# A change to a kernel

A Trainium2 kernel in raw Bass. Each change is traced through the code before it is run; then its result is given, and at the end why.

## The inputs

The reference program's inputs, by name, type and shape:

~~~text
x: float32 [8, 64, 256, 256]
L0_conv_weight_real: float32 [64, 64, 32, 32]
L0_conv_weight_imag: float32 [64, 64, 32, 32]
L1_conv_weight: float32 [64, 16, 3, 3]
L1_conv_bias: float32 [64]
L2_conv_kernel: float32 [7, 7]
L3_conv_w_in: float32 [384, 64]
L3_conv_w_dw: float32 [384, 1, 3, 3]
L3_conv_fft_filter: float32 [384, 1, 1, 8, 5]
L3_conv_w_out: float32 [64, 192]
~~~

## The kernel

This version passes the check below. Parts that the changes do not touch are left out, as marked.

~~~python
import numpy as np
import concourse.bass as bass
from concourse import mybir
from contextlib import ExitStack
FP32 = mybir.dt.float32
ALU = mybir.AluOpType
ACT = mybir.ActivationFunctionType
C, H, W = 64, 256, 256
P = 128
GROUPS = 32
MODES = 32
EPS = 1e-5
BANK = 512
CT = 8
# ... lines 15 to 23 left out
    def sbuf(self, name, shape):
        return self.stack.enter_context(self.nc.sbuf_tensor(f"{self.name}_{name}", shape, FP32))
    def psum(self, name, shape):
        return self.stack.enter_context(self.nc.psum_tensor(f"{self.name}_{name}", shape, FP32))
    def sem(self, name):
        return self.stack.enter_context(self.nc.semaphore(f"{self.name}_{name}"))
    def block(self):
        return self.stack.enter_context(self.nc.Block())
def finish_statistics(nc, name, moments, n, averager, stores, weights_dram=None):
    weighted = weights_dram is not None
    parts = weights_dram.shape[1] if weighted else 1
# ... lines 35 to 43 left out
        result = s.sbuf("result", [P, n, 2])
# ... lines 45 to 54 left out
        step = s.sem("step")
# ... lines 56 to 59 left out
        stored = s.sem("stored")
# ... lines 61 to 124 left out
        src = result[0:1, :, :].rearrange("p (b g) k -> p b g k", b=B)
        dst = stats_dram.rearrange("b (g t) k -> t b g k", t=2)
        return [(dst[t:t + 1, b, :, :], src[:, b, :, :]) for t in range(2) for b in range(B)]
    return stores
def spectral_forward(nc, x, consts, moments, modes_in, B):
    K2 = 2 * MODES
    NX = 4
    with Stage(nc, "fwd") as s:
# ... lines 133 to 136 left out
        stats = [s.sbuf(f"stats{i}", [P, CT // 2, 2, 6]) for i in range(2)]
        image_moments = s.sbuf("image_moments", [P, GROUPS, 2])
        rows_ps = [s.psum(f"rows_ps{i}", [P, 2, CT, K2]) for i in range(2)]
        QN = 4
        KQ = MODES // QN
        modes_ps = [s.psum(f"modes_ps{i}", [C, KQ, K2]) for i in range(QN)]
        consts_loaded = s.sem("consts_loaded")
# ... lines 144 to 149 left out
        may_aggregate = s.sem("may_aggregate")
        aggregated = s.sem("aggregated")
# ... lines 152 to 156 left out
            def load(b, t):
                for half in range(2):
                    src = x[b, t * CT:(t + 1) * CT, half * P:(half + 1) * P, :].rearrange("c h w -> h c w")
                    sp.dma_start(x_tile[t % NX][:, half, :, :], src).then_inc(x_loaded[t % NX], 16)
# ... lines 161 to 235 left out
def spectral_mix(nc, w_real, w_imag, stats_dram, modes_in, modes_out, B):
# ... lines 237 to 239 left out
    NB = MC // MB
    with Stage(nc, "mix") as s:
        norm = s.sbuf("norm", [P, B, 2])
        scale = s.sbuf("scale", [P, 2, B])
        shift = s.sbuf("shift", [P, B])
# ... lines 245 to 250 left out
        step = s.sem("step")
# ... lines 252 to 333 left out
def spectral_inverse(nc, x, y, consts, modes_out, moments, B):
    K2 = 2 * MODES
    with Stage(nc, "inv") as s:
# ... lines 337 to 340 left out
        rows = [s.sbuf(f"rows{i}", [P, CT, W]) for i in range(2)]
        stats = [s.sbuf(f"stats{i}", [P, CT // 2, 2, 6]) for i in range(2)]
        image_moments = s.sbuf("image_moments", [P, GROUPS, 2])
        HT = CT // 2
        rows_ps = [s.psum(f"rows_ps{i}", [K2, HT, W]) for i in range(2)]
        y_ps = [s.psum(f"y_ps{i}", [P, 2, W]) for i in range(4)]
        consts_loaded = s.sem("consts_loaded")
# ... lines 348 to 356 left out
        measured = s.sem("measured")
        may_aggregate = s.sem("may_aggregate")
        aggregated = s.sem("aggregated")
        cleared = s.sem("cleared")
# ... lines 361 to 365 left out
        def _(sp):
            sp.dma_start(g_cols[:, :], consts["g_cols"]).then_inc(consts_loaded, 16)
            sp.dma_start(g_rows[:, :, :], consts["g_rows"]).then_inc(consts_loaded, 16)
            def two_images(pair, first=False):
                for i in range(2):
                    sp.wait_ge(modes_used, pair * 2 + i + 1)
                    for top in range(2):
                        for part in range(2):
                            src = modes_out.rearrange("(r b) (x y) o -> r b y x o", r=2, y=MODES)
                            sp.dma_start(modes[i][top * MODES:(top + 1) * MODES, part, :, :],
                                         src[part ^ top, pair * 2 + i]).then_inc(modes_loaded[i], 16)
                    for t in range(NT):
                        n = (i * NT + t) % 4
                        if not first or i * NT + t >= 4:
                            sp.wait_ge(y_stored[n], pair * (32 * NT // 2) + 32 * ((i * NT + t) // 4))
# ... lines 381 to 388 left out
        def _(pool):
            with pool.Fori(0, B // 2) as pair:
                for m in range(2 * NT):
                    i, t = divmod(m, NT)
                    pool.wait_ge(measured, pair * (2 * NT) + m + 1)
                    nc.gpsimd.sem_inc(may_store, 1)
# ... lines 395 to 400 left out
        def _(pe):
            nc.tensor.sem_inc(modes_used, 2)
            pe.wait_ge(consts_loaded, 32)
            pe.wait_ge(cleared, 1)
            with pe.Fori(0, B // 2) as pair:
                for m in range(2 * NT):
                    i, t = divmod(m, NT)
                    if t == 0:
                        pe.wait_ge(modes_ready, pair * 2 + i + 1)
                    for part in range(2):
                        pe.wait_ge(rows_ready, pair * (4 * NT) + 2 * m + part + 1)
# ... lines 412 to 417 left out
                    if t == NT - 1:
                        pe.wait_ge(rows_done, pair * (4 * NT) + 2 * m + 2)
                        nc.tensor.sem_inc(modes_used, 1)
                    for part in range(2):
                        pe.wait_ge(rows_ready, pair * (4 * NT) + 2 * m + part + 3)
                        for j in range(HT // 2):
                            for half in range(2):
                                u = part * HT + j * 2 + half
                                pe.wait_ge(y_added, pair * (16 * NT) + 8 * m + u + 1)
                                c0 = part * HT + 2 * j
# ... lines 428 to 431 left out
        def _(act):
            nc.scalar.sem_inc(rows_ready, 2)
            with act.Fori(0, B // 2) as pair:
                for m in range(2 * NT):
                    i, t = divmod(m, NT)
                    if t == 0:
                        act.wait_ge(modes_loaded[i], pair * 64 + 64)
                        nc.scalar.activation(modes[i][MODES:K2, 1, :, :], modes[i][MODES:K2, 1, :, :],
                                             ACT.Copy, scale=-1.0).then_inc(modes_ready, 1)
                    for part in range(2):
                        act.wait_ge(rows_done, pair * (4 * NT) + 2 * m + part + 1)
# ... lines 443 to 445 left out
        def _(dve):
# ... lines 447 to 449 left out
            last.then_inc(cleared, 1)
            nc.vector.sem_inc(y_added, 4)
            mo = moments[:, :, :].rearrange("p (b i g) k -> p b i g k", b=B // 2, i=2)
            with dve.Fori(0, B // 2) as pair:
                for m in range(2 * NT):
                    i, t = divmod(m, NT)
                    n = m % 4
                    dve.wait_ge(x_loaded[n], pair * (32 * NT // 2) + 32 * (m // 4) + 32)
                    for j in range(CT // 2):
                        for half in range(2):
                            u = 2 * j + half
                            here = x_tile[n][:, half, 2 * j:2 * j + 2, :]
                            dve.wait_ge(y_done, pair * (16 * NT) + 8 * m + u + 1)
                            nc.vector.tensor_tensor(here, y_ps[u % 4][:, :, :], here, ALU.add).then_inc(y_added, 1)
                            if u >= 1:
                                pj, ph = divmod(u - 1, 2)
                                dve.wait_ge(y_added, pair * (16 * NT) + 8 * m + u + 4)
                                nc.vector.bn_stats(stats[m % 2][:, pj, ph, :],
                                                   x_tile[n][:, ph, 2 * pj:2 * pj + 2, :])
                    dve.wait_ge(y_added, pair * (16 * NT) + 8 * m + 8 + 4)
                    nc.vector.bn_stats(stats[m % 2][:, CT // 2 - 1, 1, :],
                                       x_tile[n][:, 1, CT - 2:CT, :]).then_inc(measured, 1)
                    dve.wait_ge(measured, pair * (2 * NT) + m + 1)
                    nc.vector.sem_inc(may_aggregate, 1)
                    for j in range(CT // 2):
                        last = nc.vector.bn_aggr(image_moments[:, t * CT // 2 + j, :], stats[m % 2][:, j, :, :])
                    if t == NT - 1:
                        last.then_inc(aggregated, 1)
                        dve.wait_ge(aggregated, pair * 2 + i + 1)
                        nc.vector.tensor_copy(mo[:, pair, i, :, :], image_moments[:, :, :])
def constants():
    k = np.arange(MODES)
    h = np.arange(H)
    ang = 2 * np.pi * np.outer(h, k) / H
    root = np.sqrt(float(H))
    cos, sin = np.cos(ang) / root, np.sin(ang) / root
    double = np.where(k == 0, 1.0, 2.0)
    f_rows = np.concatenate([cos, -sin], 1).reshape(2, P, 2 * MODES).transpose(1, 0, 2)
    f_cols = np.stack([np.concatenate([cos, -sin], 1), np.concatenate([sin, cos], 1)], 1)
    f_cols = f_cols.reshape(2, P, 2, 2 * MODES).transpose(1, 0, 2, 3)
    g_cols = np.concatenate([(cos * double).T, -(sin * double).T], 0)
    g_rows = np.concatenate([cos.T, -sin.T], 0).reshape(2 * MODES, 2, P)
    zeros = P - 2 * MODES
    g_cols = np.pad(g_cols, ((0, zeros), (0, 0)))
    g_rows = np.pad(g_rows, ((0, zeros), (0, 0), (0, 0)))
    out = {"f_rows": f_rows, "f_cols": f_cols, "g_cols": g_cols, "g_rows": g_rows,
           "average_all": np.full((P, P), 1.0 / P)}
    return {n: np.ascontiguousarray(v, dtype=np.float32) for n, v in out.items()}
# ... lines 498 to 651 stand in the diff
                nc.gpsimd.memset(normed[i][:, :, :], 0.0).then_inc(cleared, 1)
        @block.scalar
# ... lines 654 to 744 stand in the diff
KR = KS // 2
def half_layout_stores(stats_dram, B):
    def stores(result):
        pairs = []
        for q in range(2):
            src = result[64 * q:64 * q + 1, :, :].rearrange("p (b t d) k -> p b t d k", b=B, d=2)
            dst = stats_dram.rearrange("b (t q d e) k -> q e b t d k", q=2, d=2, e=2)
            pairs += [(dst[q:q + 1, e, b, :, :, :], src[:, b, :, :, :]) for e in range(2) for b in range(B)]
        return pairs
    return stores
def depthwise_mish(nc, x, y, consts, kernel_all, kernel_halo, stats_dram, moments, B):
    NS = 4
    NV = H // 64
    HB = 64
    TAPS_LOADED = 16 * 2 * KS * 2
    TILES = 4
    CAP = float(np.exp(20.0))
    with Stage(nc, "dw") as s:
        x_tile = [s.sbuf(f"x{i}", [P, NV, 4, W]) for i in range(NS)]
        norm = [s.sbuf(f"norm{i}", [P, 4, 2]) for i in range(NS)]
        padded = [s.sbuf(f"padded{i}", [P, NV, 4, W + 2 * KR]) for i in range(2)]
        edge = [s.sbuf(f"edge{i}", [P, NV, 4, W]) for i in range(2)]
        band = s.sbuf("band", [P, KS, HB])
        band_edge = s.sbuf("band_edge", [P, HB])
# ... lines 769 to 773 left out
        stats = s.sbuf("stats", [P, 2, NV, 6])
        image_moments = s.sbuf("image_moments", [P, 2 * NT, 2])
        ps = [s.psum(f"ps{v}", [P, 2, 2, W]) for v in range(NV)]
        consts_loaded = s.sem("consts_loaded")
        cleared = s.sem("cleared")
        bands_ready = s.sem("bands_ready")
        step = s.sem("step")
# ... lines 781 to 785 left out
        may_multiply = s.sem("may_multiply")
        may_gate = s.sem("may_gate")
        may_aggregate = s.sem("may_aggregate")
# ... lines 789 to 796 left out
        measured = s.sem("measured")
        aggregated = s.sem("aggregated")
# ... lines 799 to 810 left out
        def _(sp):
            for dst, src in ((k_all[:, :], kernel_all), (place[:, :, :], consts["place"]),
                             (place_halo[:, :, :], consts["place_halo"]), (k_halo[:, :], kernel_halo)):
                sp.dma_start(dst, src).then_inc(consts_loaded, 16)
            def load(b, t, first=False):
                n = t % NS
                if not first:
                    sp.wait_ge(y_stored[n], b * (YL * NT // NS) + YL * (t // NS))
                for q in range(2):
                    hp = slice(HB * q, HB * q + HB)
                    for v in range(NV):
                        sp.dma_start(x_tile[n][hp, v, :, :], set_of(x, b, t, q, v)).then_inc(x_loaded[n], 16)
                    c0 = t * CT + 4 * q
                    sp.dma_start(norm[n][hp, :, :], stats_dram[b, c0:c0 + 4, :].partition_broadcast(HB)
                                 ).then_inc(x_loaded[n], 16)
            AHEAD = NS - 1
            for t in range(AHEAD):
                load(0, t, True)
            def image(b, first, last):
                for t in range(NT):
                    sp.wait_ge(summed, (b * NT + t + 1) * NV + NV)
                    for q in range(2):
                        for v in range(NV):
                            sp.dma_start(set_of(y, b, t, q, v), x_tile[t % NS][HB * q:HB * q + HB, v, :, :]
                                         ).then_inc(y_stored[t % NS], 16)
                    nt = t + AHEAD
                    if nt < NT:
                        load(b, nt, first and nt < NS)
                    elif not last:
                        load(b + 1, nt - NT)
# ... lines 841 to 844 left out
        def _(pool):
            for i in range(2):
                nc.gpsimd.memset(padded[i][:, :, :, :], 0.0)
                nc.gpsimd.memset(edge[i][:, :, :, :], 0.0).then_inc(cleared, 1)
            pool.wait_ge(cleared, 2)
            with pool.Fori(0, B) as b:
                for t in range(NT):
                    i = t % 2
                    pool.wait_ge(normalised, b * NT + t + 1)
                    nc.gpsimd.sem_inc(may_copy, 1)
                    for q in range(2):
                        for kw in range(KS):
                            p0 = HB * q + KR * kw
# ... lines 858 to 865 left out
        def _(act):
            act.wait_ge(cleared, 2)
            def normalise(b, t):
                i, n = t % 2, t % NS
                act.wait_ge(x_loaded[n], b * (XL * NT // NS) + XL * (t // NS) + XL)
                act.wait_ge(conv_done, (b * NT + t + 1) * (NV * TILES))
                nc.scalar.sem_inc(may_normalise, 1)
                nc.scalar.activation(padded[i][:, :, 0:2, KR:KR + W], x_tile[n][:, :, 0:2, :],
                                     ACT.Identity, scale=norm[n][:, 0, 0:1], bias=norm[n][:, 0, 1:2])
                for q in range(2):
                    own, other = slice(HB * q, HB * q + HB), slice(HB - HB * q, P - HB * q)
# ... lines 877 to 880 left out
            def image(b, first, last):
                for t in range(NT):
                    if t < NT - 1:
                        normalise(b, t + 1)
                    elif not last:
                        normalise(b + 1, 0)
                    for h in range(2):
                        for v in range(2 * h, 2 * h + 2):
                            at = (b * NT + t) * NV + v
                            act.wait_ge(conv_done, (at + 1) * TILES + 2 * NV * TILES)
                            act.wait_ge(summed, at + 1)
                            nc.scalar.sem_inc(may_gate, 1)
                            nc.scalar.activation(gate[h][:, v % 2, :, :], ps[v][:, :, :, :].rearrange("p d c w -> p (d c) w"),
                                                 ACT.Exp).then_inc(exp_ready, 1)
                        half = (b * NT + t) * 2 + h
                        act.wait_ge(cap_ready, 2 * half + 2)
                        nc.scalar.activation(gate[h][:, :, :, :], gate[h][:, :, :, :], ACT.Ln, bias=1.0).then_inc(log_ready, 1)
                        act.wait_ge(log_ready, half + 1)
                        nc.scalar.activation(gate[h][:, :, :, :], gate[h][:, :, :, :], ACT.Tanh).then_inc(tanh_ready, 1)
            images(act, image)
        @block.tensor
        def _(pe):
            nc.tensor.sem_inc(conv_done, 2 * NV * TILES)
            pe.wait_ge(bands_ready, 1)
            with pe.Fori(0, B) as b:
                for t in range(NT):
# ... lines 907 to 909 left out
                    for v in range(NV):
                        pe.wait_ge(product_ready, (b * NT + t) * NV + v + 1)
                        nc.tensor.sem_inc(may_multiply, 1)
                        for kw in range(KS + 1):
                            for q in range(2):
                                for d in range(2):
                                    rows = slice(HB * q, HB * q + HB)
                                    out = HB * (q if d == 0 else 1 - q)
                                    dst = ps[v][out:out + HB, d, :, :]
# ... lines 919 to 980 left out
    src, dst = (np.arange(P) % 64)[:, None], np.arange(64)[None, :]
# ... lines 982 to 984 left out
        for kw in range(KS):
# ... lines 986 to 996 left out
    for first in (0, 32, 64, 96):
        k_halo[first:first + KR * KS] = np.repeat(turned.T, KR, axis=0)
    return np.ascontiguousarray(k_all), k_halo
PATCH = 8
CIN = 384
def patch_filter_block(nc, x, y, consts, w_in, w_dw, filt, w_out, stats_dram, B):
    S = H // PATCH
    NB = 4
    HW_ = W // 2
    PX = PATCH * PATCH
    NJ = 4
    CTS = CIN // P
    PTS = CTS - 1
    TAPS = 9
    CHAIN = TAPS - 1
    HR = PATCH // 2
    NX = 2
    with Stage(nc, "l3") as s:
        x_in = [s.sbuf(f"x_in{i}", [P, PATCH, HW_]) for i in range(NX)]
        x_res = s.sbuf("x_res", [P, PATCH // 2, W])
        normed = s.sbuf("normed", [P, 2 * NJ * 2, PATCH, PATCH])
# ... lines 1018 to 1024 left out
        norm = s.sbuf("norm", [P, B, 2])
# ... lines 1026 to 1040 left out
        consts_loaded = s.sem("consts_loaded")
# ... lines 1042 to 1046 left out
        normed_ready = s.sem("normed_ready")
# ... lines 1048 to 1077 left out
            def image(b, first, last):
                def ahead(q, i, lead):
                    if isinstance(q, int) and q + lead >= S:
                        return None if last else (b + 1, q + lead - S, (i + lead) % NB)
                    return b, q + lead, (i + lead) % NB
                def strip(q, i):
                    before = None if first and isinstance(q, int) and q == 0 else (b, q - 1, (i - 1) % NB)
                    step(before, (b, q, i), ahead(q, i, 2), ahead(q, i, 3))
                if first:
                    for i in range(NB):
                        strip(i, i)
                with eng.Fori(1 if first else 0, S // NB - 1) as j:
                    for i in range(NB):
                        strip(j * NB + i, i)
                for i in range(NB):
                    strip(S - NB + i, i)
                if last:
                    step((b, S - 1, NB - 1), None, None, None)
# ... lines 1096 to 1133 left out
            def store(b, q):
                for e in range(2):
                    sp.dma_start(rows_of(y, b, q, e), x_res[e * C:(e + 1) * C, :, :]).then_inc(y_stored, 16)
# ... lines 1137 to 1159 left out
            def image(b, last):
                tail = 2 * NB
                with sp.Fori(0, (S - tail) // NB) as j:
                    for i in range(NB):
                        step(b, j * NB + i, i, last)
                for q in range(S - tail, S):
                    step(b, q, q % NB, last)
# ... lines 1167 to 1327 left out
        def _(act):
# ... lines 1329 to 1400 left out
            def base(strip, h):
# ... lines 1402 to 1407 left out
                nc.scalar.activation(acc[h][:, :, :], grid[i][:, PTS, h * HR + kh:h * HR + kh + HR, kw:kw + W], ACT.Identity,
                                     scale=w_dw_s[:, PTS, TAPS - 1:TAPS], bias=zero[:, 0, :]).then_inc(base_ready, 1)
# ... lines 1410 to 1421 left out
            def step(ended, conv, made, begun):
# ... lines 1423 to 1455 left out
        def _(dve):
            dve.wait_ge(consts_loaded, 16 * NCONSTS)
# ... lines 1458 to 1465 left out
            def scale(strip, k):
# ... lines 1467 to 1472 left out
            def gate(strip, ct):
                q, i = number(strip), strip[2]
                for a in range(2):
                    here = gated[i % 2][ct][:, a, :, :]
# ... lines 1477 to 1479 left out
            def tap(strip, h, t):
                a, i = number(strip), strip[2]
                kh, kw = divmod(t, 3)
                if t == 0:
                    dve.wait_ge(base_ready, 2 * a + h + 1)
                else:
                    dve.wait_ge(chain, (2 * a + h) * CHAIN + t)
                nc.vector.scalar_tensor_tensor(acc[h][:, :, :], grid[i][:, PTS, h * HR + kh:h * HR + kh + HR, kw:kw + W],
                                               w_dw_s[:, PTS, t:t + 1], acc[h][:, :, :], ALU.mult, ALU.add
                                               ).then_inc(chain, 1)
# ... lines 1490 to 1495 left out
            def add_x(strip):
# ... lines 1497 to 1499 left out
                nc.vector.sem_inc(may_start, 1)
                nc.vector.tensor_tensor(x_res[:, :, :], ps_conv[:, :, 0, :], x_res[:, :, :], ALU.add
                                        ).then_inc(y_ready, 1)
            def step(ended, conv, made, begun):
# ... lines 1504 to 1530 left out
def patch_constants():
# ... lines 1532 to 1534 left out
    for kx, ky in [(kx, ky) for ky in range(n // 2 + 1) for kx in range(n)]:
        own = ky in (0, n // 2)
# ... lines 1537 to 1554 left out
def projection_layouts(w_in, w_dw, filt, w_out):
# ... lines 1556 to 1559 left out
    first = np.tile(w_out.T[0:P].reshape(4, 32, C).transpose(1, 0, 2), (4, 1, 1))
    w_out = np.concatenate([first, np.tile(w_out.T[P:CIN // 2], (2, 1))[:, None, :]], 1)
    return w_in, w_dw, filt, np.ascontiguousarray(w_out)
def build(nc, B, x, w_real, w_imag, dil_taps, dil_bias, kernel_all, kernel_halo, w_in, w_dw, filt, w_out, consts, y):
# ... lines 1564 to 1567 left out
    stats = [scratch(f"norm{i}", [B, C, 2]) for i in range(4)]
    modes_mixed = scratch("modes_mixed", [2 * B, MODES * MODES, C])
    with Stage(nc, "layer0a") as s:
        moments = s.sbuf("moments", [P, B * GROUPS, 2])
        modes_in = s.sbuf("modes_in", [P, MODES, MODES, 2 * B])
        spectral_forward(nc, x, consts, moments, modes_in, B)
        finish_statistics(nc, "norm0", moments, B * GROUPS, consts["average_all"], row_layout_stores(stats[0], B))
        spectral_mix(nc, w_real, w_imag, stats[0], modes_in, modes_mixed, B)
    with Stage(nc, "layer0b") as s:
        moments = s.sbuf("moments", [P, B * GROUPS, 2])
        spectral_inverse(nc, x, x1, consts, modes_mixed, moments, B)
        finish_statistics(nc, "norm1", moments, B * GROUPS, consts["average_all"], row_layout_stores(stats[1], B))
    with Stage(nc, "layer1") as s:
        moments = s.sbuf("moments", [P, NPARTS, B * len(DILATIONS), 2])
        dilated_conv(nc, x1, x2, dil_taps, dil_bias, stats[1], consts["slot_masks"], moments, B)
        finish_statistics(nc, "norm2", moments, B * len(DILATIONS), consts["sum_pairs"],
                          channel_layout_stores(stats[2], B), consts["part_weights"])
    with Stage(nc, "layer2") as s:
        moments = s.sbuf("moments", [P, B * 2 * NT, 2])
        depthwise_mish(nc, x2, x3, consts, kernel_all, kernel_halo, stats[2], moments, B)
        finish_statistics(nc, "norm3", moments, B * 2 * NT, consts["average_halves"], half_layout_stores(stats[3], B))
    patch_filter_block(nc, x3, y, consts, w_in, w_dw, filt, w_out, stats[3], B)
def kernel(x, L0_conv_weight_real, L0_conv_weight_imag, L1_conv_weight, L1_conv_bias, L2_conv_kernel,
           L3_conv_w_in, L3_conv_w_dw, L3_conv_fft_filter, L3_conv_w_out):
    import concourse.bacc as bacc
    from concourse.bass_utils import run_bass_kernel_spmd
    B = x.shape[0]
    consts = {**constants(), **dilated_constants(), **mish_constants(), **patch_constants()}
# ... lines 1596 to 1605 stand in the diff
    arrays = {f"in_{k}": np.ascontiguousarray(v) for k, v in arrays.items()}
    tables = {f"const_{k}": v for k, v in consts.items()}
    nc = bacc.Bacc("TRN2", target_bir_lowering=False, num_devices=1)
    def declare(name, a):
        return nc.dram_tensor(name, a.shape, mybir.dt.from_np(a.dtype), kind="ExternalInput").ap()
    ins = {k[3:]: declare(k, v) for k, v in arrays.items()}
    const_aps = {k[6:]: declare(k, v) for k, v in tables.items()}
    y = nc.dram_tensor("out_y", [B, C, H, W], FP32, kind="ExternalOutput").ap()
    build(nc, B, consts=const_aps, y=y, **ins)
    r = run_bass_kernel_spmd(nc, [{**arrays, **tables}], core_ids=[0])
    return r.results[0]["out_y"]
~~~

## The check

Each version is built for the chip and then run in the instruction-level simulator with its race detector on. The run must end, and the outputs must be finite and agree with the reference within bounds. A version can fail by a data race, a semaphore race, a deadlock, NaN or inf, wrong values, a read of memory that it has not written, or a refusal by the build. The simulator fills memory that was never written with NaN and refuses most reads of bytes that still belong to an earlier tile.

## Change 1, to the kernel above

~~~diff
--- before.py
+++ after.py
@@ -498,154 +498,150 @@
 DILATIONS = (1, 6, 12, 18)
 GROUP = C // len(DILATIONS)
 SLOTS = P // GROUP
-RUN = SLOTS - 2
 MARGIN = max(DILATIONS)
-def dilated_rows(d):
-    columns = []
-    for k in range(-(-H // (RUN * d))):
-        for f in range(d):
-            row = k * RUN * d + f - d
-            inside = [s for s in range(SLOTS) if 0 <= row + s * d < H]
-            if inside[-1] > 0:
-                columns.append((inside[0], inside[-1]))
-    return columns
-def dilated_parts(d):
-    parts = []
-    for i, (_, last) in enumerate(dilated_rows(d)):
-        last = min(last, RUN)
-        if parts and parts[-1][2] == last:
-            parts[-1][1] = i + 1
-        else:
-            parts.append([i, i + 1, last])
-    return parts
 NPARTS = 3
+def dilated_layouts(weight, bias):
+    NG = len(DILATIONS)
+    slot, channel = slot_channel()
+    w = weight.reshape(NG, GROUP, GROUP, 3, 3)
+    taps = np.zeros((P, NG, 3, P), weight.dtype)
+    for kh in range(3):
+        at = (slot[:, None] - slot[None, :] + 1 - kh) % SLOTS == 0
+        p_in, p_out = np.nonzero(at)
+        taps[p_in, :, :, p_out] = w[:, channel[p_out], channel[p_in], kh, :].transpose(1, 0, 2)
+    return taps, bias.reshape(NG, GROUP).T[channel]
+def slot_channel():
+    p = np.arange(P)
+    return p // 32 * 2 + p % 2, p % 32 // 2
+def dilated_blocks(d):
+    whole = H // (SLOTS * d)
+    runs = [(0, whole * d, SLOTS - 1)]
+    left = H - whole * SLOTS * d
+    if left:
+        last, more = divmod(left, d)
+        if more:
+            runs.append((whole * d, whole * d + more, last))
+        runs.append((whole * d + more, (whole + 1) * d, last - 1))
+    return runs
 def channel_layout_stores(stats_dram, B):
     def stores(result):
-        src = result[0:GROUP, :, :].rearrange("c (b q) k -> c b q k", b=B)
+        src = result[0:2 * GROUP:2, :, :].rearrange("c (b q) k -> c b q k", b=B)
         dst = stats_dram.rearrange("b (q c) k -> c b q k", c=GROUP)
         return [(dst[:, b, :, :], src[:, b, :, :]) for b in range(B)]
     return stores
 def dilated_conv(nc, x, y, taps_dram, bias_dram, stats_dram, slot_masks, moments, B):
     NG = len(DILATIONS)
-    NX = 3
+    NX = 2
     PAIR = BANK // W
-    LARGEST = 24
-    rows = [dilated_rows(d) for d in DILATIONS]
-    chunks = []
-    for g, d in enumerate(DILATIONS):
-        n = len(rows[g])
-        size = LARGEST // d * d if d > 1 else PAIR * (-(-n // (2 * PAIR)))
-        chunks += [(g, c, min(c + size, n)) for c in range(0, n, size)]
-    NC = len(chunks)
-    assert NC % NX == 0
-    items = [[(g, c, min(c + PAIR, c1)) for c in range(c0, c1, PAIR)] for g, c0, c1 in chunks]
-    ends = [sum(len(i) for i in items[:n + 1]) for n in range(NC)]
-    NI = ends[-1]
-    def pieces(c, output):
-        g, c0, c1 = chunks[c]
+    NPS = 7
+    runs = [dilated_blocks(d) for d in DILATIONS]
+    columns = [r[-1][1] for r in runs]
+    LARGEST = max(columns)
+    items = [n // PAIR for n in columns]
+    assert all(n % 2 == 0 for n in items)
+    NI = sum(items)
+    first_item = [sum(items[:g]) for g in range(NG)]
+    split = [24, 18]
+    assert all(split[g % NX] % d == 0 for g, d in enumerate(DILATIONS))
+    parts = [[(0, split[g % NX] // d), (split[g % NX] // d, columns[g] // d)] for g, d in enumerate(DILATIONS)]
+    NK = max(len(r) for r in runs)
+    def transfers(dram, tile, b, g, part):
         d = DILATIONS[g]
-        found = []
-        for s in (range(1, RUN + 1) if output else range(SLOTS)):
-            for k in range(c0 // d, -(-c1 // d)):
-                n = sum(a <= s <= z for a, z in rows[g][k * d:(k + 1) * d])
-                if n:
-                    first = k * RUN * d + (s - 1) * d
-                    before = found[-1] if found else None
-                    if (before and before[0] == s and before[3] == n == d
-                            and (d == 1 or before[4] + (before[2] + 1) * RUN * d <= H)):
-                        before[2] += 1
-                    else:
-                        found.append([s, k * d - c0, 1, n, first])
-        return found
-    loads = [pieces(c, False) for c in range(NC)]
-    stores = [pieces(c, True) for c in range(NC)]
-    def finished(dmas, b, c):
-        own = [16 * len(dmas[m]) for m in range(c % NX, NC, NX)]
-        return b * sum(own) + sum(own[:c // NX + 1])
-    kinds = [sorted(set(rows[g])) for g in range(NG)]
-    assert all((0, SLOTS - 1) in kinds[g] for g in range(NG))
-    NK = max(len(k) for k in kinds)
+        k0, k1 = parts[g][part]
+        whole = min(k1, H // (SLOTS * d))
+        for slot in range(SLOTS):
+            p0 = 32 * (slot // 2) + slot % 2
+            mine = tile[p0:p0 + 31:2, :, :]
+            v = dram[b, g * GROUP:(g + 1) * GROUP, :, :]
+            if whole > k0 and d == 1:
+                yield v[:, k0 * SLOTS + slot:(whole - 1) * SLOTS + slot + 1:SLOTS, :], mine[:, k0:whole, :]
+            elif whole > k0:
+                rows = v[:, k0 * SLOTS * d:whole * SLOTS * d, :].rearrange("c (k s r) w -> s c k (r w)", s=SLOTS, r=d)
+                yield rows[slot], mine[:, k0 * d:whole * d, :].rearrange("c (k r) w -> c k (r w)", r=d)
+            if k1 > whole:
+                first = whole * SLOTS * d + slot * d
+                n = min(d, H - first)
+                if n > 0:
+                    yield v[:, first:first + n, :], mine[:, whole * d:whole * d + n, :]
+    def count(g, part):
+        d = DILATIONS[g]
+        k0, k1 = parts[g][part]
+        whole = min(k1, H // (SLOTS * d))
+        tail = sum(H > (whole * SLOTS + slot) * d for slot in range(SLOTS)) if k1 > whole else 0
+        return (SLOTS if whole > k0 else 0) + tail
+    def landed(b, g, part):
+        own = [16 * count(m, part) for m in range(g % NX, NG, NX)]
+        return b * sum(own) + sum(own[:g // NX + 1])
     with Stage(nc, "dil") as s:
         raw = [s.sbuf(f"raw{i}", [P, LARGEST, W]) for i in range(NX)]
         normed = [s.sbuf(f"normed{i}", [P, LARGEST, W + 2 * MARGIN]) for i in range(NX)]
         taps = s.sbuf("taps", [P, NG, 3, P])
         bias = s.sbuf("bias", [P, NG])
-        masks = s.sbuf("masks", [P, SLOTS, SLOTS])
+        masks = s.sbuf("masks", [P, SLOTS])
         norm = s.sbuf("norm", [P, B, NG, 2])
         norm_of = s.sbuf("norm_of", [P, NG, NK, B, 2])
-        stats = s.sbuf("stats", [P, max(ends), 6])
+        stats = s.sbuf("stats", [P, NI, 6])
         image_moments = s.sbuf("image_moments", [P, NPARTS, NG, 2])
-        ps = [s.psum(f"ps{i}", [P, PAIR, W]) for i in range(8)]
+        ps = [s.psum(f"ps{i}", [P, PAIR, W]) for i in range(NPS)]
         cleared = s.sem("cleared")
         consts_loaded = s.sem("consts_loaded")
         kinds_ready = s.sem("kinds_ready")
-        loaded = [s.sem(f"loaded{i}") for i in range(NX)]
-        stored = [s.sem(f"stored{i}") for i in range(NX)]
+        loaded = [[s.sem(f"loaded{i}{part}") for part in range(2)] for i in range(NX)]
+        stored = [[s.sem(f"stored{i}{part}") for part in range(2)] for i in range(NX)]
         may_normalise = s.sem("may_normalise")
         normed_ready = s.sem("normed_ready")
-        item_done = s.sem("item_done")
+        may_multiply = s.sem("may_multiply")
+        pair_done = s.sem("pair_done")
         item_added = s.sem("item_added")
-        out_ready = s.sem("out_ready")
+        measured = s.sem("measured")
         may_aggregate = s.sem("may_aggregate")
         aggregated = s.sem("aggregated")
         block = s.block()
-        def transfers(dram, b, c, dmas):
-            g = chunks[c][0]
-            step = RUN * DILATIONS[g]
-            for slot, at, blocks, n, first in dmas[c]:
-                v = dram[b, g * GROUP:(g + 1) * GROUP, :, :]
-                tile = raw[c % NX][slot * GROUP:(slot + 1) * GROUP, at:at + blocks * n, :]
-                if n == 1:
-                    yield v[:, first:first + (blocks - 1) * step + 1:step, :], tile
-                elif blocks == 1:
-                    yield v[:, first:first + n, :], tile
-                else:
-                    v = v[:, first:first + blocks * step, :].rearrange("c (k r) w -> c k r w", r=step)
-                    yield v[:, :, 0:n, :], tile.rearrange("c (k r) w -> c k r w", r=n)
+        TILES = 8
+        NP = NI // 2
+        NORMS = sum(len(r) for r in runs)
+        def norms_before(g, n):
+            return sum(len(r) for r in runs[:g]) + n
+        def last_item(g, part):
+            return first_item[g] + -(-parts[g][part][1] * DILATIONS[g] // PAIR)
         @block.sync
         def _(sp):
-            sp.wait_ge(cleared, 2 * NX + 1)
-            for s_out in range(1, RUN + 1):
-                for kh in range(3):
-                    s_in = s_out + kh - 1
-                    sp.dma_start(taps[s_in * GROUP:(s_in + 1) * GROUP, :, :, s_out * GROUP:(s_out + 1) * GROUP],
-                                 taps_dram[:, :, 3 * kh:3 * kh + 3, :]).then_inc(consts_loaded, 16)
+            sp.wait_ge(cleared, 2 * NX)
+            sp.dma_start(taps[:, :, :, :], taps_dram).then_inc(consts_loaded, 16)
+            sp.dma_start(bias[:, :], bias_dram).then_inc(consts_loaded, 16)
+            sp.dma_start(masks[:, :], slot_masks).then_inc(consts_loaded, 16)
             for slot in range(SLOTS):
-                mine = slice(slot * GROUP, (slot + 1) * GROUP)
-                sp.dma_start(bias[mine, :], bias_dram).then_inc(consts_loaded, 16)
-                sp.dma_start(norm[mine, :, :, :], stats_dram.rearrange("b (g c) k -> c b g k", c=GROUP)
+                p0 = 32 * (slot // 2) + slot % 2
+                sp.dma_start(norm[p0:p0 + 31:2, :, :, :], stats_dram.rearrange("b (g c) k -> c b g k", c=GROUP)
                              ).then_inc(consts_loaded, 16)
-            sp.dma_start(masks[:, :, :], slot_masks).then_inc(consts_loaded, 16)
-            def load(b, c):
-                for src, dst in transfers(x, b, c, loads):
-                    sp.dma_start(dst, src).then_inc(loaded[c % NX], 16)
-            def store(b, c):
-                for dst, src in transfers(y, b, c, stores):
-                    sp.dma_start(dst, src).then_inc(stored[c % NX], 16)
-            AHEAD = NX - 1
-            for c in range(AHEAD):
-                load(0, c)
-            def image(b, first, last):
-                for c in range(NC):
-                    sp.wait_ge(out_ready, b * NC + c + 1)
-                    store(b, c)
-                    if c + AHEAD < NC or not last:
-                        if c > 0:
-                            sp.wait_ge(stored[(c - 1) % NX], finished(stores, b, c - 1))
-                        elif not first:
-                            sp.wait_ge(stored[NX - 1], finished(stores, b - 1, NC - 1))
-                        if c + AHEAD < NC:
-                            load(b, c + AHEAD)
-                        else:
-                            load(b + 1, c + AHEAD - NC)
-            image(0, True, B == 1)
-            if B > 2:
-                with sp.Fori(1, B - 1) as b:
-                    image(b, False, False)
+            def load(b, g, part):
+                for src, dst in transfers(x, raw[g % NX], b, g, part):
+                    sp.dma_start(dst, src).then_inc(loaded[g % NX][part], 16)
+            def store(b, g, part):
+                for dst, src in transfers(y, raw[g % NX], b, g, part):
+                    sp.dma_start(dst, src).then_inc(stored[g % NX][part], 16)
+            for g in range(NX):
+                for part in range(2):
+                    load(0, g, part)
+            def image(b, last):
+                for g in range(NG):
+                    for part in range(2):
+                        sp.wait_ge(measured, b * NI + last_item(g, part))
+                        store(b, g, part)
+                        ahead = g + NX
+                        if ahead < NG or not last:
+                            sp.wait_ge(stored[g % NX][part], landed(b, g, part))
+                            if ahead < NG:
+                                load(b, ahead, part)
+                            else:
+                                load(b + 1, ahead - NG, part)
             if B > 1:
-                image(B - 1, False, True)
-            for n in range(NX):
-                sp.wait_ge(stored[n], finished(stores, B - 1, NC - NX + n))
+                with sp.Fori(0, B - 1) as b:
+                    image(b, False)
+            image(B - 1, True)
+            for g in range(NG - NX, NG):
+                for part in range(2):
+                    sp.wait_ge(stored[g % NX][part], landed(B - 1, g, part))
         @block.gpsimd
         def _(pool):
             for i in range(NX):
@@ -654,91 +650,91 @@
         def _(act):
             act.wait_ge(kinds_ready, 1)
             with act.Fori(0, B) as b:
-                for c, (g, c0, c1) in enumerate(chunks):
-                    i = c % NX
-                    act.wait_ge(loaded[i], finished(loads, b, c))
-                    act.wait_ge(item_done, b * NI + (ends[c - NX] + NI if c >= NX else ends[c - NX]))
+                for g in range(NG):
+                    i = g % NX
+                    for part in range(2):
+                        act.wait_ge(loaded[i][part], landed(b, g, part))
+                    before = (g - NX) % NG
+                    end = first_item[before] + items[before] - (NI if g < NX else 0)
+                    act.wait_ge(pair_done, b * (NP * TILES) + (end // 2 + NP) * TILES)
                     nc.scalar.sem_inc(may_normalise, 1)
-                    j = c0
-                    while j < c1:
-                        end = j
-                        while end < c1 and rows[g][end] == rows[g][j]:
-                            end += 1
-                        scale = norm_of[:, g, kinds[g].index(rows[g][j]), b, :]
-                        last = nc.scalar.activation(normed[i][:, j - c0:end - c0, MARGIN:MARGIN + W],
-                                                    raw[i][:, j - c0:end - c0, :], ACT.Identity,
-                                                    scale=scale[:, 0:1], bias=scale[:, 1:2])
-                        j = end
-                    last.then_inc(normed_ready, 1)
+                    for n, (j0, j1, last) in enumerate(runs[g]):
+                        scale = norm_of[:, g, n, b, :]
+                        nc.scalar.activation(normed[i][:, j0:j1, MARGIN:MARGIN + W], raw[i][:, j0:j1, :], ACT.Identity,
+                                             scale=scale[:, 0:1], bias=scale[:, 1:2]).then_inc(normed_ready, 1)
         @block.tensor
         def _(pe):
-            nc.tensor.sem_inc(item_done, NI)
-            pe.wait_ge(consts_loaded, 16 * (RUN * 3 + SLOTS * 2 + 1))
+            nc.tensor.sem_inc(pair_done, NP * TILES)
+            pe.wait_ge(consts_loaded, 16 * (3 + SLOTS))
             with pe.Fori(0, B) as b:
-                m = 0
-                for c, (g, c0, _) in enumerate(chunks):
-                    d = DILATIONS[g]
-                    pe.wait_ge(normed_ready, b * NC + c + 1)
-                    for _, j0, j1 in items[c]:
-                        if m == 0:
-                            pe.wait_ge(item_added, b * NI + 1)
-                        elif m >= 8:
-                            pe.wait_ge(item_added, b * NI + (m - 8 + 1) + 1)
-                        for kw in range(3):
-                            col = MARGIN + (kw - 1) * d
-                            last = nc.tensor.matmul(ps[m % 8][:, 0:j1 - j0, :], taps[:, g, kw, :],
-                                                    normed[c % NX][:, j0 - c0:j1 - c0, col:col + W],
-                                                    start=(kw == 0), stop=(kw == 2))
-                        last.then_inc(item_done, 1)
-                        m += 1
+                for g, d in enumerate(DILATIONS):
+                    i, n = g % NX, columns[g]
+                    pe.wait_ge(normed_ready, b * NORMS + norms_before(g, len(runs[g])))
+                    for pair in range(items[g] // 2):
+                        m = first_item[g] + 2 * pair
+                        pe.wait_ge(item_added, b * NI + m + 2)
+                        nc.tensor.sem_inc(may_multiply, 1)
+                        for turn in range(2):
+                            for kw in range(3):
+                                col = MARGIN + (kw - 1) * d
+                                for j in range(4):
+                                    for h in range(2):
+                                        e = h ^ turn
+                                        c0 = (2 * pair + e) * PAIR
+                                        c1 = c0 + PAIR
+                                        shift = d if (h, j) == (0, 3) else -d if (h, j) == (1, 0) else 0
+                                        a0, a1 = max(c0 + shift, 0), min(c1 + shift, n)
+                                        alone = d > 1 and (j == 0 and c0 < d or j == 3 and c1 > n - d)
+                                        if a0 >= a1:
+                                            continue
+                                        out = ps[(m + e) % NPS][32 * j:32 * j + 32, a0 - shift - c0:a1 - shift - c0, :]
+                                        last = nc.tensor.matmul(
+                                            out, taps[64 * h:64 * h + 64, g, kw, 32 * j:32 * j + 32],
+                                            normed[i][64 * h:64 * h + 64, a0:a1, col:col + W],
+                                            start=(kw == 0 and (turn == 0 or alone)), stop=(kw == 2 and (turn == 1 or alone)))
+                                        if kw == 2 and (turn == 1 or alone):
+                                            last.then_inc(pair_done, 1)
         @block.vector
         def _(dve):
             for i in range(NX):
                 nc.vector.memset(raw[i][:, :, :], 0.0).then_inc(cleared, 1)
             nc.vector.memset(image_moments[:, :, :, :], 0.0)
-            nc.vector.memset(taps[:, :, :, :], 0.0).then_inc(cleared, 1)
-            nc.vector.sem_inc(item_added, 1)
-            dve.wait_ge(consts_loaded, 16 * (RUN * 3 + SLOTS * 2 + 1))
+            nc.vector.sem_inc(item_added, NPS)
+            dve.wait_ge(consts_loaded, 16 * (3 + SLOTS))
             for g in range(NG):
-                for k, (lo, hi) in enumerate(kinds[g]):
-                    last = nc.vector.tensor_scalar(norm_of[:, g, k, :, :], norm[:, :, g, :],
-                                                   masks[:, lo, hi:hi + 1], None, ALU.mult)
+                for n, (_, _, final) in enumerate(runs[g]):
+                    last = nc.vector.tensor_scalar(norm_of[:, g, n, :, :], norm[:, :, g, :],
+                                                   masks[:, final:final + 1], None, ALU.mult)
             last.then_inc(kinds_ready, 1)
             mo = moments[:, :, :, :].rearrange("p m (b q) k -> p m b q k", b=B)
             with dve.Fori(0, B) as b:
-                m = 0
-                for c, (g, c0, c1) in enumerate(chunks):
-                    for _, j0, j1 in items[c]:
-                        dve.wait_ge(item_done, b * NI + m + 1 + NI)
-                        here = raw[c % NX][:, j0 - c0:j1 - c0, :]
-                        nc.vector.scalar_tensor_tensor(here, ps[m % 8][:, 0:j1 - j0, :], bias[:, g:g + 1], here,
+                for g in range(NG):
+                    for item in range(items[g]):
+                        m = first_item[g] + item
+                        dve.wait_ge(pair_done, b * (NP * TILES) + (m // 2 + 1 + NP) * TILES)
+                        here = raw[g % NX][:, item * PAIR:item * PAIR + PAIR, :]
+                        nc.vector.scalar_tensor_tensor(here, ps[m % NPS][:, :, :], bias[:, g:g + 1], here,
                                                        ALU.add, ALU.add).then_inc(item_added, 1)
-                        dve.wait_ge(item_added, b * NI + m + 1 + 1)
-                        last = nc.vector.bn_stats(stats[:, m, :], here)
-                        m += 1
-                    last.then_inc(out_ready, 1)
-                    if c1 == len(rows[g]):
-                        dve.wait_ge(out_ready, b * NC + c + 1)
-                        nc.vector.sem_inc(may_aggregate, 1)
-                        m0 = m - -(-c1 // PAIR)
-                        for part, (j0, j1, _) in enumerate(dilated_parts(DILATIONS[g])):
-                            last = nc.vector.bn_aggr(image_moments[:, part, g, :],
-                                                     stats[:, m0 + j0 // PAIR:m0 + -(-j1 // PAIR), :])
-                        if g == NG - 1:
-                            last.then_inc(aggregated, 1)
+                        dve.wait_ge(item_added, b * NI + m + 1 + NPS)
+                        nc.vector.bn_stats(stats[:, m, :], here).then_inc(measured, 1)
+                    dve.wait_ge(measured, b * NI + first_item[g] + items[g])
+                    nc.vector.sem_inc(may_aggregate, 1)
+                    for part, (j0, j1, _) in enumerate(runs[g]):
+                        last = nc.vector.bn_aggr(image_moments[:, part, g, :],
+                                                 stats[:, first_item[g] + j0 // PAIR:first_item[g] + j1 // PAIR, :])
+                last.then_inc(aggregated, 1)
                 dve.wait_ge(aggregated, b + 1)
                 for part in range(NPARTS):
                     nc.vector.tensor_copy(mo[:, part, b, :, :], image_moments[:, part, :, :])
 def dilated_constants():
-    slot = np.arange(P) // GROUP
-    pair = np.arange(P) % GROUP // 2
-    first, last = np.meshgrid(np.arange(SLOTS), np.arange(SLOTS), indexing="ij")
-    masks = (slot[:, None, None] >= first) & (slot[:, None, None] <= last)
+    slot, channel = slot_channel()
+    masks = slot[:, None] <= np.arange(SLOTS)
     weights = np.zeros((P, NPARTS, len(DILATIONS)))
     for g, d in enumerate(DILATIONS):
-        for part, (j0, j1, last) in enumerate(dilated_parts(d)):
-            weights[:, part, g] = ((slot >= 1) & (slot <= last)) * (j1 - j0) / (2.0 * H)
+        for part, (j0, j1, last) in enumerate(dilated_blocks(d)):
+            weights[:, part, g] = (slot <= last) * (j1 - j0) / (2.0 * H)
     assert np.allclose(weights.sum((0, 1)), C // len(DILATIONS) // 2)
+    pair = channel // 2
     out = {"sum_pairs": pair[:, None] == pair[None, :], "slot_masks": masks, "part_weights": weights}
     return {n: np.ascontiguousarray(v, dtype=np.float32) for n, v in out.items()}
 KS = 7
@@ -1596,10 +1592,10 @@
     kernel_all, kernel_halo = mish_kernels(np.asarray(L2_conv_kernel))
     w_in, w_dw, filt, w_out = projection_layouts(*map(np.asarray, (L3_conv_w_in, L3_conv_w_dw, L3_conv_fft_filter,
                                                                   L3_conv_w_out)))
+    dil_taps, dil_bias = dilated_layouts(np.asarray(L1_conv_weight), np.asarray(L1_conv_bias))
     arrays = {
         "x": np.asarray(x), "w_real": np.asarray(L0_conv_weight_real), "w_imag": np.asarray(L0_conv_weight_imag),
-        "dil_taps": np.asarray(L1_conv_weight).reshape(4, 16, 16, 9).transpose(2, 0, 3, 1),
-        "dil_bias": np.asarray(L1_conv_bias).reshape(4, 16).T,
+        "dil_taps": dil_taps, "dil_bias": dil_bias,
         "kernel_all": kernel_all, "kernel_halo": kernel_halo,
         "w_in": w_in, "w_dw": w_dw, "filt": filt, "w_out": w_out,
     }
~~~

### Trace

1. Hunks in order.
- The helpers `dilated_rows` and `dilated_parts` go; `dilated_layouts`, `slot_channel` and `dilated_blocks` arrive. Partition p now holds slot `p // 32 * 2 + p % 2`, channel `p % 32 // 2`.
- `channel_layout_stores` reads partitions 0, 2, ..., 30.
- Buffers: `raw` and `normed` become 2 tiles of 36 columns, `ps` 7 banks, `masks` [P, 8]; `taps` is loaded whole.
- Semaphores: `loaded` and `stored` split by part; `pair_done` and `measured` replace `item_done` and `out_ready`; `may_multiply` is new.
- SP, ACT, PE and DVE loops are rewritten; PE uses 64-row by 32-column tiles.
- Constants and host arrays follow the layout.

2. Shapes. `dilated_blocks` gives d=1: (0,32,7); d=6: (0,30,7),(30,34,2),(34,36,1); d=12: (0,24,7),(24,28,5),(28,36,4); d=18: (0,18,7),(18,22,6),(22,36,5). Columns are 32, 36, 36, 36; items 16, 18, 18, 18; NI=70, NP=35. Parts split at columns 24, 18, 24, 18, so both groups sharing a `raw` tile split at the same column. The weights assert holds: for d=6, 240+12+4=256 rows, times 16/512, is 8.

3. Space. `raw` was 3·24 columns and is 2·36; `normed` likewise. `taps` is unchanged, `masks` shrinks, and seven one-bank tiles fit eight banks.

4. Do the transfer counts match `count`? g=1 part 1 has k0=3, whole=5: 8 transfers, plus tails at rows 240, 246, 252, giving 11; `count` gives 8+3. g=2 part 1 has whole=2, not above k0, and six tails (slot 5 at row 252, n=4). g=3 part 1 has seven. `count` agrees, so `landed` gives exact totals. A later load on the same semaphore follows `sp.wait_ge(stored[g % NX][part], ...)`, itself after `measured`, so it cannot fill an earlier ACT wait.

5. Host layout. `taps[p_in, :, :, p_out]` has shape (N, NG, 3), as has the transposed right side. The modulo puts slot 7 to slot 0 in block (h=1, j=0), and slot 0 to slot 7 in (h=0, j=3). These blocks contain only the wrap taps, because slots 4-6 do not feed slots 0-1 and slots 1-3 do not feed 6-7. A wrap crosses one block of d columns, which is `shift`: +d for (0,3), -d for (1,0).

6. Start values and preamble. Two `raw` memsets and two Pool memsets reach `cleared` 4, as SP awaits. Constant DMAs number 3+8=11, matching `16 * (3 + SLOTS)`. The removed `taps` memset is unnecessary, since one DMA writes all of `taps`. The unsignalled `image_moments` memset is followed in the DVE FIFO by the operation that raises `kinds_ready`; ACT, PE and then DVE's `pair_done` wait follow from it. The first `bn_aggr` therefore has a path from that memset.

7. Are PSUM slots reused safely? PE waits `item_added >= b*70 + m + 2` with 7 credited. For m=6 that is 8, so one item is added; bank 6 is new and bank 0 (item 7) was used by item 0, now read. A middle pair m=34 needs 36, so 29 items are added (0 to 28); item 35 reuses the bank of item 28. At m=68 the need is 70, so items 0-62 are added, and item 69 follows item 62. 70 is a multiple of 7, so the cycle continues across images.

8. Does each pair give eight increments? In the interior, all eight (e, j) blocks fire at turn 1, kw=2. For d=6, pair 0: e=0 j=0 has only h=0, in turn 0, and `alone` fires it there; the shifted turn 1 block has a1<=0 and is skipped. e=1 j=0 skips turn 0, and h=0 in turn 1 starts and stops. For d=18, pair 4, e=0 (c0=16) j=3 is not alone since c1=18 is not above 18; its shifted range is 34:36. e=1 (c0=18) j=0 reads 0:2. At the last pair j=3 is alone and only h=1 exists. Always eight.

9. Is a start bit missing or wrong? For d=1, `alone` is false. The partial wrap at c0=0 belongs to e=0, h=1, hence turn 1, and writes column 1 only after turn 0 filled both. The partial at c1=32 belongs to e=1, h=0, turn 1, column 0. Turn 0 wraps are full: e=0 has c1<=30, e=1 has c0>=2. For even d a wrap block is wholly present or absent. `first_mm` clears one bank on one 32-partition quadrant, exactly one j, so no group erases another.

10. DVE waits `(m // 2 + 1 + 35) * 8` with 280 credited; m=0 needs 288, the first pair. ACT for g=2 has end=16, asking 8 pairs. For g=0, end=52-70=-18, asking 208 at b=0 (already met) and 488 at b=1, which is 26 pairs of image 0. The cycle ACT, PE, DVE, SP has no wait on its own future: g=2's loads need only group 0 measured and stored.

11. Do `raw` loads overtake readers? Part 0 of group 0 stores after 12 measured items (columns 0-23), then group 2 reloads those columns; DVE works on 24 and above. ACT read all of `raw` before PE began. DVE waits `item_added` before `bn_stats`, so `measured` covers the add.

12. Unloaded tail slots hold old finite values; the first memset covers columns never loaded. Their scale and bias are masked to zero, so `normed` is zero there. Their statistics carry weight zero, and they are not stored. `bn_aggr` ranges such as 0:15, 15:17, 17:18 are whole items.

13. Is step-2 partition addressing legal? Only DMAs use it, in dim 0. Compute operands keep unit partition steps; matmul bases are 0/64 for rows and 32j for outputs.

14. Row tiles sharing a bank: `e = h ^ turn` keeps concurrent halves in different banks during a turn. At the turn boundary, h=1's kw=2 write to e=1 and h=0's kw=0 write to the same bank and quadrant have no semaphore between them. For j=0 six matmuls stand between. The Trainium skill warns that different row tiles must not write one bank at once and that software must synchronise them; it also says matmuls start and complete in program order. Order makes the sums right, but overlap of two streams at the boundary is not excluded by a printed line. Whether the check models tile overlap is not shown, so this remains a possible B.

15. Weighing: counts, flags, shapes and buffer reuse close. The riskiest access is the turn boundary of step 14, held only by TensorE program order and `e = h ^ turn`. The forecast is a pass, with a data race or bank conflict as the main alternative.

Verdict before the run: it passes the check (chance of passing: 66 in 100).

### Result

The version failed with a data race.

~~~text
PsumBankConflict: PSUM bank conflict (core 0): PE WRITE(dil_ps1) and the earlier PE WRITE(dil_ps1) both use PSUM bank 1, partitions 0-31, and nothing orders them: the earlier instruction is PE instruction #5142 and engine PE is only synchronized with PE instructions through #5124. PSUM collision: two Tensor Engine matmuls from different row tiles (stationary operands at SBUF partitions 64 and 0, tiling mode 64x32) write the same PSUM bank quadrant (partitions 0-31 and 0-31) without ordering. The PE array runs different row tiles of one tiling mode concurrently; on trn2 this is NRT error 1004 (PSUM_COLLISION) at 4 or more fp32 columns per matmul and silently wrong sums at 1-2 columns.
Prior Instruction I-5148 :  PE Matmult out=[dt.float32@dil_ps1_set:[[512, 32], [1, 512]]] in=[dt.float32@dil_normed0_set+673079:[[10512, 64], [292, 2], [1, 256]], dt.float32@dil_taps_set+98560:[[1536, 64], [1, 32]]] start_tensor_calc=False stop_tensor_calc=False tile_size=(64, 32) tile_position=(64, 0) 
Current Instruction I-5155 :  PE Matmult out=[dt.float32@dil_ps1_set:[[512, 32], [1, 512]]] in=[dt.float32@dil_normed0_set+601:[[10512, 64], [292, 2], [1, 256]], dt.float32@dil_taps_set:[[1536, 64], [1, 32]]] start_tensor_calc=False stop_tensor_calc=False tile_size=(64, 32) tile_position=(0, 0) 
~~~

## Trying a fix

Step 14 names this turn boundary. I-5148 is turn 0, kw=2, j=0, h=1: offset 673079 is row 64, column 1, col 19, writing dil_ps1. I-5155 is turn 1, kw=0, j=0, h=0: offset 601. A repair needs a completion wait between turns, covering every tile both turns write.

~~~diff
--- before.py
+++ after.py
@@ -593,4 +593,5 @@
         may_multiply = s.sem("may_multiply")
         pair_done = s.sem("pair_done")
+        turn_done = s.sem("turn_done")
         item_added = s.sem("item_added")
         measured = s.sem("measured")
@@ -600,4 +601,5 @@
         TILES = 8
         NP = NI // 2
+        CROSSED = 4 * NI - sum(d for d in DILATIONS if d > 1)
         NORMS = sum(len(r) for r in runs)
         def norms_before(g, n):
@@ -668,4 +670,5 @@
             pe.wait_ge(consts_loaded, 16 * (3 + SLOTS))
             with pe.Fori(0, B) as b:
+                crossed = 0
                 for g, d in enumerate(DILATIONS):
                     i, n = g % NX, columns[g]
@@ -676,4 +679,7 @@
                         nc.tensor.sem_inc(may_multiply, 1)
                         for turn in range(2):
+                            if turn == 1:
+                                pe.wait_ge(turn_done, b * CROSSED + crossed)
+                                nc.tensor.sem_inc(may_multiply, 1)
                             for kw in range(3):
                                 col = MARGIN + (kw - 1) * d
@@ -695,4 +701,7 @@
                                         if kw == 2 and (turn == 1 or alone):
                                             last.then_inc(pair_done, 1)
+                                        elif kw == 2:
+                                            last.then_inc(turn_done, 1)
+                                            crossed += 1
         @block.vector
         def _(dve):
~~~

Each tile written in both turns now signals its last turn 0 matmul, and turn 1 waits for all of them. Tiles marked `alone` use one row tile and keep their `pair_done` increment, so no matmul carries two. The new count is the risk: 280 tiles less 6+12+18 alone gives 244 per image, equal to the final `crossed`. Later pairs take other banks until `item_added` frees one. A hidden second fault remains possible, but a pass is likely. Chance of passing: 87 in 100.

The patched version passed the check.

The run confirms that the completion wait between the turns removes the conflict and that the counts close; the patched version was not run on a chip. It cures the fault: the h=0 and h=1 split and `e = h ^ turn` stay. It gives up the overlap of one turn's tail with the next turn's start, across all banks and quadrants. The `sem_inc(may_multiply, 1)` added after the wait was not tested alone, so its need is not proven.

## Why change 1 failed

The Trainium skill's PSUM page gives the deciding rule: different row tiles must not write one bank and quadrant at once, and software must synchronise them. It measured error 1004 for such writes at 4 or more columns per matmul; these write 512. Whether this pair overlaps on a chip was not run. The earlier kernel was safe because `taps[:, g, kw, :]` used all 128 rows, leaving one row tile.

The trace in hindsight. Step 14 found the turn boundary, and its "six matmuls stand between" is right. It went wrong in letting "Order makes the sums right" carry weight. In-order starts and ends do not prevent overlap: the Trainium skill's TensorE page shows matmuls of different row groups starting about 4 ns apart. Doubt over "Whether the check models tile overlap" was no reason for a pass, since the check names data races and a missing wait was already established.

Step 15 leans on program order and `e = h ^ turn` to hold the access; that expression hands the bank from one row tile to the other, and program order does not keep the two apart. Step 7 tested only reuse across items through `item_added`, never the handover inside a pair. The printed turn loop, with no wait in it, settled the case beforehand. The counts in steps 4, 8 and 10 recount correctly, and the patched version still rests on them.

To carry over. To look for, when a change lets matmuls from different row tiles of one tiling mode write one PSUM bank and quadrant, whether or not they accumulate and even at disjoint columns: an explicit TensorE drain, or a wait on the completion of one row tile's last write, before the other's first; TensorE program order and intervening matmuls do not replace it.
